# A change to a kernel

A Trainium2 kernel in raw Bass. Each change is traced through the code before it is run; then its result is given, and at the end why.

## The inputs

From the reference program:

~~~python
kernel_name = 'mk_perceiver_d1_seqx_r2_d4f21a'
~~~

The reference program's inputs, by name, type and shape:

~~~text
x: float32 [1, 512, 512]
ctx_768: float32 [1, 8192, 384]
L0_xattn_Wq: float32 [512, 512]
L0_xattn_bq: float32 [512]
L0_xattn_Wk: float32 [384, 512]
L0_xattn_bk: float32 [512]
L0_xattn_Wv: float32 [384, 512]
L0_xattn_bv: float32 [512]
L0_xattn_Wo: float32 [512, 512]
L0_xattn_bo: float32 [512]
L0_attn_Wq: float32 [512, 512]
L0_attn_Wk: float32 [512, 512]
L0_attn_Wv: float32 [512, 512]
L0_attn_Wo: float32 [512, 512]
L0_ffn_gate_w: float32 [512, 8]
L0_ffn_gate_b: float32 [8]
L0_ffn_w1: float32 [8, 512, 2048]
L0_ffn_b1: float32 [8, 2048]
L0_ffn_w2: float32 [8, 2048, 512]
L0_ffn_b2: float32 [8, 512]
~~~

## The kernel

This version passes the check below. Parts that the changes do not touch are left out, as marked.

~~~python
import numpy as np
import concourse.bass as bass
from concourse import mybir
from contextlib import ExitStack
F32 = mybir.dt.float32
F32R = mybir.dt.float32r
I32 = mybir.dt.int32
ALU = mybir.AluOpType
ACT = mybir.ActivationFunctionType
AX = mybir.AxisListType
P = 128
T, C, CK = 512, 512, 384
N = 8192
H, D = 16, 32
NT = T // P
NC = C // P
NK = CK // P
G, HG = NC, P // D
EPS = 1e-5
E, HID = 8, 2048
KB = 512
# ... lines 22 to 24 left out
RING = 4
def bank(ps, i, n=512):
    return ps[:, i * 512:i * 512 + n]
def next_place(nc):
    return (nc.sbuf_base + 31) // 32 * 32
# ... lines 30 to 44 stand in the diff
        for t in tiles:
            dve.bn_stats(self.stats[:, t, :], src[:, t, :]).then_inc(self.stats_done, 1)
        for t in tiles:
            dve.wait_ge(self.stats_done, before * NT + t + 1)
            dve.bn_aggr(self.mv[:, t, :], self.stats[:, t, :]).then_inc(self.mv_done, 1)
    def scalar_roots(self, act, before):
        act.wait_ge(self.mv_done, before * NT + NT)
        act.activation(self.std[:, :], self.mv[:, :, 1], ACT.Sqrt, bias=self.eps[:, 0:1]).then_inc(self.std_done, 1)
    def vector_normalise(self, dve, before, src, dst):
        dve.wait_ge(self.std_done, before + 1)
        dve.reciprocal(self.rstd[:, :], self.std[:, :]).then_inc(self.rstd_done, 1)
        dve.wait_ge(self.rstd_done, before + 1)
        for t in range(NT):
            dve.tensor_scalar(dst[:, t, :], src[:, t, :], self.mv[:, t, 0:1], self.rstd[:, t:t + 1],
                              ALU.subtract, ALU.mult).then_inc(self.xn_done, 1)
# ... lines 60 to 71 left out
    def scalar_keep(self, act, before, dst):
        for k in range(1, NC, 2):
            act.wait_ge(self.turned, before * NC + k + 1)
            act.copy(dst[:, k, :], bank(self.ps, k)).then_inc(self.act_kept, 1)
# ... lines 76 to 82 stand in the diff
        def sb(ctx, name, shape, dt=F32):
            return ctx.enter_context(nc.sbuf_tensor(name, shape, dt))
        def sem(ctx, name):
            return ctx.enter_context(nc.semaphore(name))
        qs = wide[:, :, :].rearrange("p (j g) t -> p j g t", j=HG)
        qf = x1
        wk = [sb(outer, f"wk_{x}", [P, NK, C], F32R) for x in "hl"]
        wv = [sb(outer, f"wv_{x}", [P, NK, C], F32R) for x in "hl"]
        craw = sb(outer, "ctx_raw", [P, NK, KB])
        dacc_at = next_place(nc)
        dacc = sb(outer, "den_acc", [P, G, HG, T])
        ctxT = d["ctxT"].rearrange("(k p) n -> p k n", p=P)
        with ExitStack() as ctx:
            ks_at = next_place(nc)
            ks = sb(ctx, "k_stack", [P, G, HG, KB], F32R)
            khl = [sb(ctx, f"k_split{i}", [P, 2, KB], F32R) for i in range(2)]
# ... lines 99 to 102 left out
            pr = [sb(ctx, f"probs{i}", [P, HG, T]) for i in range(RING - 1)] + [x1]
# ... lines 104 to 124 left out
            with nc.Block() as block:
# ... lines 126 to 140 left out
                    def stack(b, g):
                        sp.wait_ge(kl_kept, b * G + g + 1)
                        for j in range(HG):
                            for half in range(2):
                                sp.dma_start(ks[64 * half:64 * half + 64, g, j, :].bitcast(F32),
                                             khl[g % 2][D * j:D * j + D, :, :].bitcast(F32)).then_inc(k_stacked[g], 16)
# ... lines 147 to 373 left out
                def _(dve):
# ... lines 375 to 410 left out
                    def blocks(it, first=False, last=False):
                        for par in range(2):
                            b = it * 2 + par
                            end = last and par == 1
                            for i in range(U):
# ... lines 416 to 427 left out
                                if c == 2:
# ... lines 429 to 432 left out
                                    else:
                                        if not (first and par == 0 and g == 1):
                                            dve.wait_ge(o_kept, b * G + g - 1)
                                        keep_o(b, g - 1, n - 2)
                    blocks(0, first=True)
                    with dve.Fori(1, NB // 2 - 1) as it:
                        blocks(it)
# ... lines 440 to 446 stand in the diff
        def sb(name, shape, dt=F32):
            return ctx.enter_context(nc.sbuf_tensor(name, shape, dt))
        def sem(name):
            return ctx.enter_context(nc.semaphore(name))
        wk, wv = sb("g_wk", [P, NK, C]), sb("g_wv", [P, NK, C])
        cx = sb("g_ctx", [P, NK, KB])
        kb, vb = sb("g_k", [P, G, KB]), sb("g_v", [P, CB, C])
        c_in, k_made, v_made, kv_kept, stored = \
            [sem(n) for n in ("g_c_in", "g_k_made", "g_v_made", "g_kv_kept", "g_stored")]
        ctxT = d["ctxT"].rearrange("(k p) n -> p k n", p=P)
# ... lines 457 to 485 left out
            def _(pool):
                pool.memset(even[:, :], 1.0 / N)
            @block.scalar
            def _(act):
                with act.Fori(0, NB) as b:
                    act.wait_ge(stored, b * 32 + 32)
                    for g in range(G):
                        act.wait_ge(k_made, b * G + g + 1)
                        act.activation(kb[:, g, :], bank(ps, g), ACT.Identity, bias=s.bk[:, g:g + 1])\
                           .then_inc(kv_kept, 1)
            @block.vector
            def _(dve):
                with dve.Fori(0, NB) as b:
                    dve.wait_ge(stored, b * 32 + 32)
                    for c in range(CB):
                        dve.wait_ge(v_made, b * CB + c + 1)
                        dve.tensor_copy(vb[:, c, :], bank(ps, 4 + c)).then_inc(kv_kept, 1)
def general_heads(s, d, kT_d, v_d, even, oacc):
    nc, ps = s.nc, s.ps
    o_d, m_d = [nc.dram_tensor(n, (C, T), F32).ap() for n in ("o_d", "mean_d")]
    CLAMP = 10000.0
    NS = N // 512
    with ExitStack() as ctx:
        def sb(name, shape, dt=F32):
            return ctx.enter_context(nc.sbuf_tensor(name, shape, dt))
        def sem(name):
            return ctx.enter_context(nc.semaphore(name))
        q, k, v = sb("g_qh", [D, P]), sb("g_kh", [D, N]), sb("g_vh", [P, N // P, D])
        sc, eq, pT = sb("g_sc", [P, N]), sb("g_eq", [P, N]), sb("g_pT", [P, N // P, P])
        ot, mt = sb("g_ot", [D, P]), sb("g_mt", [D, P])
        own, flag, mx, nmx = sb("g_own", [P, 1]), sb("g_flag", [P, 1]), sb("g_mx", [P, 1]), sb("g_nmx", [P, 1])
        den, rden = sb("g_den", [P, 1]), sb("g_rden", [P, 1])
        mean, om = [eq[:, i * G * T:(i + 1) * G * T].rearrange("p (g t) -> p g t", g=G) for i in range(2)]
# ... lines 519 to 573 left out
            def _(pool):
                pool.memset(mt[:, :], 0.0).then_inc(stored, 32)
            @block.scalar
            def _(act):
                with act.Fori(0, H) as h:
                    with act.Fori(0, NT) as t:
                        r = h * NT + t
                        act.wait_ge(max_done, r + 1)
                        act.activation(sc[:, :], sc[:, :], ACT.Exp, bias=nmx[:, 0:1], accum_out=den[:, 0:1])\
                           .then_inc(e_done, 1)
# ... lines 584 to 621 left out
def general_cross(s, d, oacc):
    nc = s.nc
    kT_d, v_d = nc.dram_tensor("kT_d", (C, N), F32).ap(), nc.dram_tensor("v_d", (N, C), F32).ap()
# ... lines 625 to 631 stand in the diff
            return ctx.enter_context(nc.sbuf_tensor(name, shape, dt))
        def sem(name):
# ... lines 634 to 642 stand in the diff
        wo_in, xb_in = sem("wo_in"), sem("xb_in")
        wide_b = (E * HID // P, E * C // P)
        braw = [sb(f"bias_{i}", [P, n]) for i, n in enumerate(wide_b)]
# ... lines 646 to 654 stand in the diff
                sp.dma_start(wo[:, :, :], d["Wo"].rearrange("(k p) n -> p k n", p=P)).then_inc(wo_in, 16)
                sp.dma_start(bo[:, :], d["bo"].partition_broadcast(P)).then_inc(xb_in, 16)
                sp.dma_start(x[:, :, :], d["x"].rearrange("(t p) c -> p t c", p=P)).then_inc(xb_in, 16)
# ... lines 658 to 669 left out
            def _(pe):
# ... lines 671 to 676 left out
                for g in range(G):
                    pe.wait_ge(o_ready, g + 1)
                    for t in range(NT):
                        last = pe.matmul(bank(ps, 4 + t), on[:, g, t * P:t * P + P], wo[:, g, :],
# ... lines 681 to 691 stand in the diff
                for i in range(2):
                    pool.wait_ge(bias_high, i + 1)
                    pool.tensor_tensor(bl[i][:, :], braw[i][:, :], bh[i][:, :].bitcast(F32), ALU.subtract)\
                        .then_inc(bias_low, 1)
            @block.vector
            def _(dve):
                for g in range(G):
                    dve.wait_ge(den_made, g + 1)
# ... lines 700 to 721 stand in the diff
                    act.wait_ge(div_done, g + 1)
                    act.activation(on[:, g, :], on[:, g, :], ACT.Identity, bias=s.bv[:, g:g + 1])\
                       .then_inc(o_ready, 1)
# ... lines 725 to 730 stand in the diff
        def sb(name, shape, dt=F32):
            return ctx.enter_context(nc.sbuf_tensor(name, shape, dt))
        def sem(name):
            return ctx.enter_context(nc.semaphore(name))
        wo = sb("wo_x", [P, NC, C])
        bo = sb("bo_x", [P, C])
        x = sb("x_again", [P, NT, C])
        loaded, o_ready, y_made, out_sum = [sem(n) for n in ("f_loaded", "o_ready", "y_made", "out_sum")]
        with nc.Block() as block:
            @block.sync
            def _(sp):
                sp.dma_start(wo[:, :, :], d["Wo"].rearrange("(k p) n -> p k n", p=P)).then_inc(loaded, 16)
                sp.dma_start(bo[:, :], d["bo"].partition_broadcast(P)).then_inc(loaded, 16)
                sp.dma_start(x[:, :, :], d["x"].rearrange("(t p) c -> p t c", p=P)).then_inc(loaded, 16)
# ... lines 745 to 754 left out
            def _(dve):
                for t in range(NT):
                    dve.wait_ge(y_made, t + 1)
                    dve.wait_ge(out_sum, t + 1)
                    dve.tensor_tensor(x_out[:, t, :], x[:, t, :], bank(ps, t), ALU.add)
            @block.scalar
            def _(act):
                for g in range(G):
                    act.activation(oacc[:, g, :], oacc[:, g, :], ACT.Identity, bias=s.bv[:, g:g + 1])\
                       .then_inc(o_ready, 1)
            @block.gpsimd
            def _(pool):
# ... lines 767 to 773 stand in the diff
            return ctx.enter_context(nc.sbuf_tensor(name, shape, dt))
# ... lines 775 to 798 stand in the diff
        tot = sum(width)
# ... lines 800 to 814 stand in the diff
                for half, part in enumerate((qh, ql)):
                    src = part[D * j:D * j + D, g:g + 2, :].bitcast(F32).rearrange("p g t -> p (g t)")
                    eng.dma_start(qs[64 * half:64 * half + 64, j, g:g + 2, :].bitcast(F32)
                                  .rearrange("p g t -> p (g t)"),
                                  src.unsqueeze(1).broadcast_to([D, 2, 2 * T])).then_inc(q_in[g // 2], 16)
        def stack_k(eng, g):
            eng.wait_ge(kl_done, g + 2)
            for j in range(HG):
                for half in range(2):
                    eng.dma_start(ks[64 * half:64 * half + 64, j, g:g + 2, :].bitcast(F32)
                                  .rearrange("p g t -> p (g t)"),
                                  khl[D * j:D * j + D, :, g:g + 2, :].bitcast(F32)
                                  .rearrange("p s g t -> p s (g t)")).then_inc(k_in[g // 2], 16)
# ... lines 828 to 834 stand in the diff
                    for i in range(2):
                        if g == 0:
                            pe.wait_ge(wl_done, i + 1)
# ... lines 838 to 844 left out
                for t in range(NT):
                    pe.wait_ge((ql_done, kl_done)[t % 2], t // 2 + 1)
                    for k in range(NC):
                        for m, (a, b) in enumerate(parts):
                            last = pe.matmul(bank(ps, t), xnT[b][:, k, t * P:t * P + P], (wh, wl)[a][2][:, k, :],
                                             start=(k == 0 and m == 0), stop=(k == NC - 1 and m == 2))
# ... lines 851 to 858 stand in the diff
                       .then_inc(xl_kept, 1)
                for g in range(G):
                    dve.wait_ge(proj, 2 * g + 1)
# ... lines 862 to 866 left out
                    dve.tensor_tensor(ql[:, g, :], qf[:, g, :], qh[:, g, :].bitcast(F32), ALU.subtract)\
                       .then_inc(ql_done, 1)
                    dve.wait_ge(k_step, g + 1)
                    dve.tensor_tensor(khl[:, 1, g, :], bank(ps, 2 * g + 1), khl[:, 0, g, :].bitcast(F32),
# ... lines 871 to 882 stand in the diff
                    act.wait_ge(proj, 2 * g + 2)
                    act.copy(khl[:, 0, g, :], bank(ps, 2 * g + 1)).then_inc(k_step, 1)
                for t in range(NT):
                    act.wait_ge(proj, 2 * G + t + 1)
# ... lines 887 to 892 stand in the diff
            def _(pool):
                for i in range(3):
                    pool.wait_ge(wh_done, i + 1)
                    pool.tensor_tensor(wl[i][:, :, :], w[i][:, :, :], wh[i][:, :, :].bitcast(F32), ALU.subtract)\
                        .then_inc(wl_done, 1)
# ... lines 898 to 911 stand in the diff
                stack_q(sp, 2)
                stack_k(sp, 2)
            @block.tensor
            def _(pe):
                def scores(h):
# ... lines 917 to 924 left out
                def turn(h):
# ... lines 926 to 930 left out
                    for c in range(NT):
                        for t in range(c, NT):
                            at = 1536 + tfirst[c] + (t - c) * P
# ... lines 934 to 966 left out
            def _(dve):
                def finish(h):
                    dve.wait_ge(e_done, h * NT + NT)
                    dve.reciprocal(rden[:, h, :], den[:, h, :]).then_inc(r_done, 1)
                    dve.wait_ge(r_done, h + 1)
                    for t in (0, 1, 3):
                        p = sc[h % SR][:, kept[t]:kept[t] + width[t]]
                        dve.tensor_scalar(p, p, rden[:, h, t:t + 1], None, ALU.mult).then_inc(n_done, 1)
# ... lines 975 to 1005 left out
                keep_o(G - 1)
                for t in range(NT):
# ... lines 1008 to 1014 stand in the diff
                    g, j = h // HG, h % HG
                    act.wait_ge(t_made, h + 1)
                    if h >= 2 * HG and h % HG == 0:
                        act.wait_ge(o_made, h // HG - 1)
# ... lines 1019 to 1021 left out
                for h in range(H):
                    act.wait_ge(nm_done, h + 1)
                    for t in range(NT):
                        p = sc[h % SR][:, kept[t]:kept[t] + width[t]]
                        act.activation(p, p, ACT.Exp, bias=nmx[:, h, t:t + 1],
                                       accum_out=den[:, h, t:t + 1]).then_inc(e_done, 1)
# ... lines 1028 to 1031 left out
            def _(pool):
                def scale(h):
# ... lines 1034 to 1037 left out
                for h in range(H):
                    if h >= SR:
                        pool.wait_ge(m_done, (h - SR + 1) * NT)
                    pool.tensor_scalar(bias[h % SR][:, :], strip[:, :], 2.0 ** (-8.0 / H * (h + 1)), None, ALU.mult)\
                        .then_inc(bias_done, 1)
                    if h >= 2:
# ... lines 1044 to 1049 stand in the diff
    HC = HID // 512
    TILES = T // P + E
    with ExitStack() as ctx:
        def sb(name, shape, dt=F32):
            return ctx.enter_context(nc.sbuf_tensor(name, shape, dt))
        def sem(name):
            return ctx.enter_context(nc.semaphore(name))
# ... lines 1057 to 1068 left out
        wh = [sb(f"wsplit_h{i}", [P, 4, 512], F32R) for i in range(HC)]
        wl = [sb(f"wsplit_l{i}", [P, 4, 512], F32R) for i in range(HC)]
        wh_done, wl_done, w2_used, h_made = [sem(n) for n in ("wh_done", "wl_done", "w2_used", "h_made")]
# ... lines 1072 to 1085 left out
        with ExitStack() as rc:
            def rb(name, shape, dt=F32):
                return rc.enter_context(nc.sbuf_tensor(name, shape, dt))
# ... lines 1089 to 1107 left out
            step, lg_made, shifted, exped, rank_made, oh_ready, put_done, slots_made, cleared = \
                [rc.enter_context(nc.semaphore(n)) for n in ("r_step", "lg_made", "shifted", "exped", "rank_made",
# ... lines 1110 to 1164 left out
                def _(pool):
                    pool.memset(brow[:, :].bitcast(F32), 0.0)
                    pool.memset(pick[:, :].bitcast(F32), 0.0).then_inc(cleared, 1)
                    pool.wait_ge(cleared, 1)
                    pool.memset(pick[0:2, :].bitcast(F32), 1.0)
# ... lines 1170 to 1256 left out
        with ExitStack() as ec:
            def eb(name, shape, dt=F32):
                return ec.enter_context(nc.sbuf_tensor(name, shape, dt))
            def esem(name):
                return ec.enter_context(nc.semaphore(name))
# ... lines 1262 to 1445 left out
DEN_MIN, DEN_MAX = 1e-6, 1e20
def layer(nc, d, out):
    s = Stage()
    s.nc = nc
    with ExitStack() as ctx:
        def sb(name, shape, dt=F32):
            return ctx.enter_context(nc.sbuf_tensor(name, shape, dt))
        s.ps = ctx.enter_context(nc.psum_tensor("psum", [P, 4096], F32))
        s.ident = sb("ident", [P, P])
        s.cols = sb("cols", [P, 12])
        s.bq, s.bk, s.bv = s.cols[:, 0:4], s.cols[:, 4:8], s.cols[:, 8:12]
        s.eps = sb("eps", [P, 1])
        s.ones = sb("ones", [P, P])
# ... lines 1459 to 1464 stand in the diff
        wide = attention.enter_context(nc.sbuf_tensor("wide", [P, 16, 512], F32R))
        s.w = [nc.alloc_sbuf_tensor_at(f"w{n}_s", [P, NC, C], F32, offset=s.wide_at + 4 * i * NC * C)
               for i, n in enumerate("qkvo")]
        s.w_loaded = ctx.enter_context(nc.semaphore("s_loaded"))
# ... lines 1469 to 1480 stand in the diff
    import concourse.bacc as bacc
    from concourse.bass_utils import run_bass_kernel_spmd
    f = lambda n: np.asarray(inputs[n])
    col = lambda a: np.ascontiguousarray(a.reshape(-1, P).T)
    arrays = {
# ... lines 1486 to 1498 left out
        "iota_m": np.arange(P, dtype=np.float32) - P,
        "token": np.arange(1, T + 1, dtype=np.float32).reshape(NT, P).T.copy(),
        "marks": P * np.arange(T // P + 9, dtype=np.float32),
# ... lines 1502 to 1507 stand in the diff
    d = {n: nc.dram_tensor("in_" + n, a.shape, mybir.dt.from_np(a.dtype), kind="ExternalInput").ap()
         for n, a in arrays.items()}
    out = nc.dram_tensor("out", (T, C), F32, kind="ExternalOutput").ap()
# ... lines 1511 to 1513 left out
~~~

## The check

Each version is built for the chip and then run in the instruction-level simulator with its race detector on. The run must end, and the outputs must be finite and agree with the reference within bounds. A version can fail by a data race, a semaphore race, a deadlock, NaN or inf, wrong values, a read of memory that it has not written, or a refusal by the build. The simulator fills memory that was never written with NaN and refuses most reads of bytes that still belong to an earlier tile.

## Change 1, to the kernel above

~~~diff
--- before.py
+++ after.py
@@ -30,15 +30,15 @@
 class Stage:
     pass
 class LayerNorm:
-    def __init__(self, s, ctx):
+    def __init__(self, s, ctx, name="ln"):
         nc = s.nc
         self.ps, self.eps, self.ident = s.ps, s.eps, s.ident
         self.stats, self.mv, self.std, self.rstd = \
-            [ctx.enter_context(nc.sbuf_tensor("ln_" + n, shape, F32))
+            [ctx.enter_context(nc.sbuf_tensor(name + "_" + n, shape, F32))
              for n, shape in (("stats", [P, NT, 6]), ("mv", [P, NT, 2]), ("std", [P, NT]), ("rstd", [P, NT]))]
         (self.stats_done, self.mv_done, self.std_done, self.rstd_done, self.xn_done, self.turned, self.dve_kept,
          self.act_kept) = \
-            [ctx.enter_context(nc.semaphore("ln_" + n))
+            [ctx.enter_context(nc.semaphore(name + "_" + n))
              for n in ("stats_done", "mv_done", "std_done", "rstd_done", "xn_done", "turned", "dve_kept", "act_kept")]
     def vector_moments(self, dve, before, src, tile=None):
         tiles = range(NT) if tile is None else (tile,)
@@ -76,7 +76,7 @@
     def wait_kept(self, eng, before):
         eng.wait_ge(self.dve_kept, (before + 1) * NC // 2)
         eng.wait_ge(self.act_kept, (before + 1) * NC // 2)
-def cross_attention(s, d, wide, oacc, x1, bad):
+def cross_attention(s, d, wide, oacc, x1):
     nc, ps = s.nc, s.ps
     outer = ExitStack()
     with outer:
@@ -440,7 +440,7 @@
                     blocks(NB // 2 - 1, last=True)
                     dve.wait_ge(o_kept, NB * G - 1)
                     keep_o(NB - 1, G - 1, NB * U)
-        test_and_output(s, d, oacc, dacc, x1, bad)
+        test_and_output(s, d, oacc, dacc, x1)
 def general_keys_values(s, d, kT_d, v_d, even):
     nc, ps = s.nc, s.ps
     with ExitStack() as ctx:
@@ -625,7 +625,14 @@
     with nc.sbuf_tensor("g_even", [P, P], F32) as even:
         general_keys_values(s, d, kT_d, v_d, even)
         general_heads(s, d, kT_d, v_d, even, oacc)
-def test_and_output(s, d, oacc, dacc, x_out, bad):
+def sums(act, s, layer, g, junk, den, rden, o, junk_free):
+    at = (layer * G + g) * 3
+    for i, (src, scale) in enumerate(((den, 1.0), (rden, 1.0), (o, 0.0))):
+        if 3 * g + i:
+            act.wait_ge(junk_free, 3 * g + i)
+        act.activation(junk[:, :], src, ACT.Copy, scale=scale, accum_out=s.sums[:, at + i:at + i + 1])\
+           .then_inc(junk_free, 1)
+def test_and_output(s, d, oacc, dacc, x_out):
     nc, ps = s.nc, s.ps
     with ExitStack() as ctx:
         def sb(name, shape, dt=F32):
@@ -634,9 +641,7 @@
             return ctx.enter_context(nc.semaphore(name))
         rden = sb("rden", [P, G, T])
         on = sb("o_divided", [P, G, T])
-        low = sb("low", [P, G, T])
-        mid = sb("mid", [P, G, T])
-        okm = sb("ok_min", [P, 1])
+        junk = sb("junk", [P, T])
         wo = sb("wo_t", [P, NC, C])
         bo = sb("bo_t", [P, C])
         x = sb("x_t", [P, NT, C])
@@ -646,9 +651,8 @@
         bh = [sb(f"bias_h{i}", [P, n], F32R) for i, n in enumerate(wide_b)]
         bl = [sb(f"bias_l{i}", [P, n], F32R) for i, n in enumerate(wide_b)]
         bias_in, bias_high, bias_low = sem("bias_in"), sem("bias_high"), sem("bias_low")
-        den_made, rec_done, div_done, o_ready, low_done, mid_done, min_done, sum_made, y_made, out_sum = \
-            [sem(n) for n in ("den_made", "rec_done", "div_done", "o_ready_t", "low_done", "mid_done",
-                              "min_done", "sum_made", "y_made_t", "out_sum_t")]
+        den_made, rec_done, div_done, o_ready, y_made, out_sum, junk_free = \
+            [sem(n) for n in ("den_made", "rec_done", "div_done", "o_ready_t", "y_made_t", "out_sum_t", "junk_free")]
         with nc.Block() as block:
             @block.sync
             def _(sp):
@@ -681,11 +685,8 @@
                                          start=(g == 0), stop=(g == G - 1))
                         if g == G - 1:
                             last.then_inc(y_made, 1)
-                pe.wait_ge(min_done, 1)
-                pe.matmul(ps[:, 0:1], s.ones[:, :], okm[:, :], start=True, stop=True).then_inc(sum_made, 1)
             @block.gpsimd
             def _(pool):
-                pool.tensor_scalar(mid[:, :, :], oacc[:, :, :], 0.0, 0.0, ALU.mult, ALU.is_equal).then_inc(mid_done, 1)
                 pool.wait_ge(xb_in, 32)
                 for t in range(NT):
                     pool.tensor_tensor(x[:, t, :], x[:, t, :], bo[:, :], ALU.add).then_inc(out_sum, 1)
@@ -700,22 +701,10 @@
                     dve.reciprocal(rden[:, g, :], bank(ps, g)).then_inc(rec_done, 1)
                     dve.wait_ge(rec_done, g + 1)
                     dve.tensor_tensor(on[:, g, :], oacc[:, g, :], rden[:, g, :], ALU.mult).then_inc(div_done, 1)
-                for g in range(G):
-                    dve.tensor_scalar(low[:, g, :], bank(ps, g), DEN_MIN, None, ALU.is_ge).then_inc(low_done, 1)
-                for g in range(G):
-                    dve.wait_ge(low_done, g + 1)
-                    dve.scalar_tensor_tensor(low[:, g, :], bank(ps, g), DEN_MAX, low[:, g, :], ALU.is_le,
-                                             ALU.mult).then_inc(low_done, 1)
-                dve.wait_ge(low_done, 2 * G)
-                dve.wait_ge(mid_done, 1)
-                dve.tensor_tensor_reduce(out=low[:, :, :], in0=low[:, :, :], in1=mid[:, :, :], scale=1.0, scalar=2.0,
-                                         op0=ALU.add, op1=ALU.min, accum_out=okm[:, :]).then_inc(min_done, 1)
                 for t in range(NT):
                     dve.wait_ge(y_made, t + 1)
                     dve.wait_ge(out_sum, t + 1)
                     dve.tensor_tensor(x_out[:, t, :], x[:, t, :], bank(ps, 4 + t), ALU.add)
-                dve.wait_ge(sum_made, 1)
-                dve.tensor_scalar(bad[:, :], ps[:, 0:1], 2.0 * P, None, ALU.is_lt)
             @block.scalar
             def _(act):
                 for g in range(G):
@@ -725,6 +714,8 @@
                 act.wait_ge(bias_in, 32)
                 for i in range(2):
                     act.copy(bh[i][:, :], braw[i][:, :]).then_inc(bias_high, 1)
+                for g in range(G):
+                    sums(act, s, 0, g, junk, bank(ps, g), rden[:, g, :], oacc[:, g, :], junk_free)
 def cross_output(s, d, oacc, x_out):
     nc, ps = s.nc, s.ps
     with ExitStack() as ctx:
@@ -767,7 +758,7 @@
                 pool.wait_ge(loaded, 48)
                 for t in range(NT):
                     pool.tensor_tensor(x[:, t, :], x[:, t, :], bo[:, :], ALU.add).then_inc(out_sum, 1)
-def self_attention(s, d, x, x_out):
+def self_attention(s, d, x, x_out, bad):
     nc, ps = s.nc, s.ps
     with ExitStack() as ctx:
         def sb(name, shape, dt=F32):
@@ -775,24 +766,264 @@
         def sem(name):
             return ctx.enter_context(nc.semaphore(name))
         w = s.w
-        strip = sb("strip", [P, T])
+        WIDTH = [T - P * c for c in range(NT)]
+        TOT = sum(WIDTH)
+        COL = (0, 512, 1024, 896)
         qs = sb("q_stack_s", [P, HG, G, T], F32R)
         ks = sb("k_stack_s", [P, HG, G, T], F32R)
         v = sb("v_s", [P, NT, C])
         qh, ql = sb("qh_s", [P, G, T], F32R), sb("ql_s", [P, G, T], F32R)
         khl = sb("khl_s", [P, 2, G, T], F32R)
+        xn_at = next_place(nc)
+        xn = sb("xn2", [P, NT, C])
+        qf = nc.alloc_sbuf_tensor_at("qf_s", [P, G, T], F32, offset=xn_at)
+        early_at = next_place(nc)
+        xnT = [sb(f"xnT2_{i}", [P, NC, T], F32R) for i in "hl"]
+        wh = [sb(f"w{n}_high", [P, NC, C], F32R) for n in "qkv"]
+        wl = [nc.alloc_sbuf_tensor_at(f"w{n}_low", [P, NC, C], F32R, offset=s.wide_at + 4 * i * NC * C)
+              for i, n in enumerate("qkv")]
+        pr = [nc.alloc_sbuf_tensor_at(f"probs_s{i}", [P, HG, TOT], F32, offset=early_at + 4 * i * HG * TOT)
+              for i in range(2)]
+        oT, rden, junk = sb("oT", [P, G, T]), [sb(f"rden_s{i}", [P, T]) for i in range(2)], sb("junk_s", [P, T])
+        causal = sb("causal", [P, 3, P])
+        okm, fine, limit = sb("ok_min", [P, 1]), sb("fine", [P, 6 * G]), sb("limit", [P, 6 * G])
+        (wh_done, wl_done, xh_kept, xl_kept, proj, q_step, k_step, ql_done, kl_done, v_kept, alibi_in, causal_in) = \
+            [sem(n) for n in ("wh_done_s", "wl_done_s", "xh_kept", "xl_kept", "s_proj", "q_step", "k_step_s",
+                              "ql_done_s", "kl_done_s", "v_kept_s", "alibi_in", "causal_in")]
+        q_in = [sem(f"q_in{g}") for g in range(G // 2)]
+        k_in = [sem(f"k_in{g}") for g in range(G // 2)]
+        (s_made, e_done, masked, den_made, o_made, r_done, o_kept, y_made, x_done, junk_free, min_done, fine_done,
+         sum_made) = \
+            [sem(n) for n in ("s_made", "e_done", "masked", "den_made_s", "o_made_s", "r_done", "o_kept_s", "y_made_s",
+                              "x_done_s", "junk_free_s", "min_done", "fine_done", "sum_made")]
+        def stack_q(eng, g):
+            eng.wait_ge(ql_done, g + 2)
+            for j in range(HG):
+                for first, part, copies in ((32, qh, 2), (96, ql, 1)):
+                    src = part[D * j:D * j + D, g:g + 2, :].bitcast(F32).rearrange("p g t -> p (g t)")
+                    if copies > 1:
+                        src = src.unsqueeze(1).broadcast_to([D, copies, 2 * T])
+                    eng.dma_start(qs[first:first + D * copies, j, g:g + 2, :].bitcast(F32)
+                                  .rearrange("p g t -> p (g t)"), src).then_inc(q_in[g // 2], 16)
+        def stack_k(eng, g):
+            eng.wait_ge(kl_done, g + 2)
+            for j in range(HG):
+                for first, parts in ((32, slice(0, 2)), (96, slice(0, 1))):
+                    n = parts.stop
+                    eng.dma_start(ks[first:first + D * n, j, g:g + 2, :].bitcast(F32)
+                                  .rearrange("p g t -> p (g t)"),
+                                  khl[D * j:D * j + D, parts, g:g + 2, :].bitcast(F32)
+                                  .rearrange("p s g t -> p s (g t)")).then_inc(k_in[g // 2], 16)
+        with nc.Block() as block:
+            @block.sync
+            def _(sp):
+                sp.dma_start(causal[:, :, :], d["causal"]).then_inc(causal_in, 16)
+                sp.dma_start(limit[:, :], d["limit"].partition_broadcast(P)).then_inc(causal_in, 16)
+                stack_q(sp, 0)
+                stack_q(sp, 2)
+                stack_k(sp, 2)
+            @block.gpsimd
+            def _(pool):
+                for rows, stack in (("alibi_q", qs), ("alibi_k", ks)):
+                    pool.dma_start(stack[0:32, :, :, :], d[rows]).then_inc(alibi_in, 16)
+                pool.wait_ge(s.ln.xn_done, 2 * NT)
+                for i in range(3):
+                    pool.wait_ge(wh_done, i + 1)
+                    pool.tensor_tensor(wl[i][:, :, :], w[i][:, :, :], wh[i][:, :, :].bitcast(F32), ALU.subtract)\
+                        .then_inc(wl_done, 1)
+                stack_k(pool, 0)
+            @block.tensor
+            def _(pe):
+                s.ln.tensor_turn(pe, 1, xn)
+                pe.wait_ge(xl_kept, NC)
+                parts = ((0, 0), (0, 1), (1, 0))
+                def project(g):
+                    for i in range(2):
+                        n = 0
+                        for a, b in parts:
+                            if g == 0 and a == 1:
+                                pe.wait_ge(wl_done, i + 1)
+                            for k in range(NC):
+                                last = pe.matmul(bank(ps, 2 * g + i), (wh, wl)[a][i][:, k, g * P:g * P + P],
+                                                 xnT[b][:, k, :], start=(n == 0), stop=(n == 3 * NC - 1))
+                                n += 1
+                        last.then_inc(proj, 1)
+                pe.wait_ge(wh_done, 2)
+                project(0)
+                project(1)
+                pe.wait_ge(wl_done, 3)
+                for t in range(NT):
+                    pe.wait_ge((ql_done, kl_done)[t % 2], t // 2 + 1)
+                    for k in range(NC):
+                        for m, (a, b) in enumerate(parts):
+                            last = pe.matmul(bank(ps, t), xnT[b][:, k, t * P:t * P + P], (wh, wl)[a][2][:, k, :],
+                                             start=(k == 0 and m == 0), stop=(k == NC - 1 and m == 2))
+                    last.then_inc(proj, 1)
+                project(2)
+                project(3)
+                def scores(h):
+                    if h % (2 * HG) == 0:
+                        pe.wait_ge(q_in[h // (2 * HG)], 128)
+                        pe.wait_ge(k_in[h // (2 * HG)], 128)
+                    if h >= 2:
+                        pe.wait_ge(e_done, h - 1)
+                    for c in range(NT):
+                        at = 1536 * (h % 2) + COL[c]
+                        last = pe.matmul(ps[:, at:at + WIDTH[c]], ks[:, h % HG, h // HG, c * P:c * P + P],
+                                         qs[:, h % HG, h // HG, c * P:T], start=True, stop=True)
+                    last.then_inc(s_made, 1)
+                def over_keys(g, out, stationary):
+                    for c in range(NT):
+                        for j in range(HG):
+                            h = g * HG + j
+                            at = COL[c]
+                            last = pe.matmul(ps[D * j:D * j + D, out * 512 + c * P:out * 512 + T], stationary(c, h),
+                                             pr[g % 2][:, j, at:at + WIDTH[c]], start=(c == 0), stop=(c == NT - 1),
+                                             tile_position=(0, D * j), skip_group_check=True)
+                    return last
+                def weighted(g):
+                    pe.wait_ge(masked, g * HG + HG)
+                    if g:
+                        pe.wait_ge(o_kept, g)
+                        pe.wait_ge(junk_free, 3 * g - 2)
+                    over_keys(g, 7, lambda c, h: s.ones[:, 0:D]).then_inc(den_made, 1)
+                    over_keys(g, 6, lambda c, h: v[:, c, h * D:h * D + D]).then_inc(o_made, 1)
+                pe.wait_ge(alibi_in, 32)
+                pe.wait_ge(v_kept, NT)
+                scores(0)
+                pe.wait_ge(ql_done, 3)
+                pe.wait_ge(kl_done, 3)
+                scores(1)
+                pe.wait_ge(ql_done, G)
+                pe.wait_ge(kl_done, G)
+                for h in range(H):
+                    if h + 2 < H:
+                        scores(h + 2)
+                    if h and h % HG == 0:
+                        weighted(h // HG - 1)
+                weighted(G - 1)
+                for g in range(G):
+                    pe.wait_ge(o_kept, g + 1)
+                    for t in range(NT):
+                        last = pe.matmul(bank(ps, t), oT[:, g, t * P:t * P + P], w[3][:, g, :],
+                                         start=(g == 0), stop=(g == G - 1))
+                        if g == G - 1:
+                            last.then_inc(y_made, 1)
+                pe.wait_ge(min_done, 1)
+                pe.matmul(ps[:, 4 * 512:4 * 512 + 1], s.ones[:, :], okm[:, :], start=True, stop=True)\
+                  .then_inc(sum_made, 1)
+            @block.vector
+            def _(dve):
+                s.ln.vector_moments(dve, 1, x)
+                s.ln.vector_normalise(dve, 1, x, xn)
+                for k in range(NC):
+                    dve.wait_ge(xh_kept, k + 1)
+                    dve.tensor_tensor(xnT[1][:, k, :], bank(ps, k), xnT[0][:, k, :].bitcast(F32), ALU.subtract)\
+                       .then_inc(xl_kept, 1)
+                for g in range(G):
+                    n = 2 * g + (NT if g >= 2 else 0)
+                    dve.wait_ge(proj, n + 1)
+                    dve.tensor_scalar(qf[:, g, :], bank(ps, 2 * g), float(D) ** -0.5, None, ALU.mult)\
+                       .then_inc(q_step, 1)
+                    dve.wait_ge(q_step, 2 * g + 1)
+                    dve.tensor_copy(qh[:, g, :], qf[:, g, :]).then_inc(q_step, 1)
+                    dve.wait_ge(q_step, 2 * g + 2)
+                    dve.tensor_tensor(ql[:, g, :], qf[:, g, :], qh[:, g, :].bitcast(F32), ALU.subtract)\
+                       .then_inc(ql_done, 1)
+                    dve.wait_ge(k_step, g + 1)
+                    dve.tensor_tensor(khl[:, 1, g, :], bank(ps, 2 * g + 1), khl[:, 0, g, :].bitcast(F32),
+                                      ALU.subtract).then_inc(kl_done, 1)
+                def finish(g):
+                    dve.wait_ge(den_made, g + 1)
+                    if g >= 2:
+                        dve.wait_ge(junk_free, 3 * (g - 2) + 2)
+                    dve.reciprocal(rden[g % 2][:, :], bank(ps, 7)).then_inc(r_done, 1)
+                    dve.wait_ge(r_done, g + 1)
+                    dve.wait_ge(o_made, g + 1)
+                    dve.tensor_tensor(oT[:, g, :], bank(ps, 6), rden[g % 2][:, :], ALU.mult).then_inc(o_kept, 1)
+                dve.wait_ge(causal_in, 32)
+                for h in range(H):
+                    dve.wait_ge(e_done, h + 1)
+                    p = pr[h // HG % 2][:, h % HG, :]
+                    wide_p = p.rearrange("p (a b) -> p a b", b=128)[:, 0:9:4, :]
+                    rest = p[:, COL[3]:COL[3] + P]
+                    dve.scalar_tensor_tensor(wide_p, wide_p, BIG, causal[:, :, :], ALU.min, ALU.mult)
+                    dve.scalar_tensor_tensor(rest, rest, BIG, causal[:, 0, :], ALU.min, ALU.mult).then_inc(masked, 1)
+                    if h % HG == 1 and h > HG:
+                        finish(h // HG - 1)
+                finish(G - 1)
+                for t in range(NT):
+                    dve.wait_ge(y_made, t + 1)
+                    dve.tensor_tensor(x_out[:, t, :], x[:, t, :], bank(ps, t), ALU.add).then_inc(x_done, 1)
+                    dve.wait_ge(x_done, t + 1)
+                    s.ln.vector_moments(dve, 2, x_out, t)
+                    if t == 0:
+                        dve.wait_ge(junk_free, 3 * G)
+                        dve.tensor_tensor(fine[:, :], s.sums[:, :], limit[:, :], ALU.is_le).then_inc(fine_done, 1)
+                        dve.wait_ge(fine_done, 1)
+                        dve.tensor_reduce(okm[:, :], fine[:, :], AX.X, ALU.min).then_inc(min_done, 1)
+                dve.wait_ge(sum_made, 1)
+                dve.tensor_scalar(bad[:, :], ps[:, 4 * 512:4 * 512 + 1], float(P), None, ALU.is_lt)
+            @block.scalar
+            def _(act):
+                act.wait_ge(s.w_loaded, 64)
+                act.copy(wh[0][:, :, :], w[0][:, :, :]).then_inc(wh_done, 1)
+                s.ln.scalar_roots(act, 1)
+                act.copy(wh[1][:, :, :], w[1][:, :, :]).then_inc(wh_done, 1)
+                for k in range(NC):
+                    act.wait_ge(s.ln.turned, NC + k + 1)
+                    act.copy(xnT[0][:, k, :], bank(ps, k)).then_inc(xh_kept, 1)
+                act.copy(wh[2][:, :, :], w[2][:, :, :]).then_inc(wh_done, 1)
+                for g in range(2):
+                    act.wait_ge(proj, 2 * g + 2)
+                    act.copy(khl[:, 0, g, :], bank(ps, 2 * g + 1)).then_inc(k_step, 1)
+                for t in range(NT):
+                    act.wait_ge(proj, 4 + t + 1)
+                    act.copy(v[:, t, :], bank(ps, t)).then_inc(v_kept, 1)
+                for g in range(2, G):
+                    act.wait_ge(proj, NT + 2 * g + 2)
+                    act.copy(khl[:, 0, g, :], bank(ps, 2 * g + 1)).then_inc(k_step, 1)
+                def test(g):
+                    act.wait_ge(r_done, g + 1)
+                    act.wait_ge(o_kept, g + 1)
+                    sums(act, s, 1, g, junk, bank(ps, 7), rden[g % 2][:, :], oT[:, g, :], junk_free)
+                for h in range(H):
+                    act.wait_ge(s_made, h + 1)
+                    if h >= 2 * HG:
+                        act.wait_ge(o_made, h // HG - 1)
+                    act.activation(pr[h // HG % 2][:, h % HG, :], ps[:, 1536 * (h % 2):1536 * (h % 2) + TOT], ACT.Exp)\
+                       .then_inc(e_done, 1)
+                    if h % HG == 2 and h > HG:
+                        test(h // HG - 1)
+                test(G - 1)
+def general_self(s, d, x, x_out):
+    nc, ps = s.nc, s.ps
+    with ExitStack() as ctx:
+        def sb(name, shape, dt=F32):
+            return ctx.enter_context(nc.sbuf_tensor(name, shape, dt))
+        def sem(name):
+            return ctx.enter_context(nc.semaphore(name))
+        w = s.w
+        ln = LayerNorm(s, ctx, "lng")
+        w_again = sem("Gw_again")
+        strip = sb("Gstrip", [P, T])
+        qs = sb("Gq_stack_s", [P, HG, G, T], F32R)
+        ks = sb("Gk_stack_s", [P, HG, G, T], F32R)
+        v = sb("Gv_s", [P, NT, C])
+        qh, ql = sb("Gqh_s", [P, G, T], F32R), sb("Gql_s", [P, G, T], F32R)
+        khl = sb("Gkhl_s", [P, 2, G, T], F32R)
         early = ctx.enter_context(ExitStack())
         def eb(name, shape, dt=F32):
             return early.enter_context(nc.sbuf_tensor(name, shape, dt))
         xn_at = next_place(nc)
-        xn = eb("xn2", [P, NT, C])
-        qf = nc.alloc_sbuf_tensor_at("qf_s", [P, G, T], F32, offset=xn_at)
-        xnT = [eb(f"xnT2_{i}", [P, NC, T], F32R) for i in "hl"]
-        wh = [eb(f"w{n}_high", [P, NC, C], F32R) for n in "qkv"]
-        wl = [nc.alloc_sbuf_tensor_at(f"w{n}_low", [P, NC, C], F32R, offset=s.wide_at + 4 * i * NC * C)
+        xn = eb("Gxn2", [P, NT, C])
+        qf = nc.alloc_sbuf_tensor_at("Gqf_s", [P, G, T], F32, offset=xn_at)
+        xnT = [eb(f"GxnT2_{i}", [P, NC, T], F32R) for i in "hl"]
+        wh = [eb(f"Gw{n}_high", [P, NC, C], F32R) for n in "qkv"]
+        wl = [nc.alloc_sbuf_tensor_at(f"Gw{n}_low", [P, NC, C], F32R, offset=s.wide_at + 4 * i * NC * C)
               for i, n in enumerate("qkv")]
-        wh_done, wl_done, xh_kept, xl_kept = [sem(n) for n in ("wh_done_s", "wl_done_s", "xh_kept", "xl_kept")]
-        strip_in = sem("strip_in")
+        wh_done, wl_done, xh_kept, xl_kept = [sem("G" + n) for n in ("wh_done_s", "wl_done_s", "xh_kept", "xl_kept")]
+        strip_in = sem("Gstrip_in")
         first = [0, P, 512, 1024]
         width = [P * (t + 1) for t in range(NT)]
         kept = [sum(width[:t]) for t in range(NT)]
@@ -800,15 +1031,15 @@
         tfirst = [0, 1024, 512, 512 + 256]
         twidth = [T - P * c for c in range(NT)]
         tkept = [sum(twidth[:c]) for c in range(NT)]
-        proj = sem("s_proj")
-        q_step, k_step, ql_done, kl_done = [sem(n) for n in ("q_step", "k_step_s", "ql_done", "kl_done_s")]
-        v_kept = sem("v_kept_s")
-        q_in = [sem(f"q_in{g}") for g in range(G // 2)]
-        k_in = [sem(f"k_in{g}") for g in range(G // 2)]
+        proj = sem("Gs_proj")
+        q_step, k_step, ql_done, kl_done = [sem("G" + n) for n in ("q_step", "k_step_s", "ql_done", "kl_done_s")]
+        v_kept = sem("Gv_kept_s")
+        q_in = [sem(f"Gq_in{g}") for g in range(G // 2)]
+        k_in = [sem(f"Gk_in{g}") for g in range(G // 2)]
         bias_done, s_made, m_done, nm_done, e_done, r_done, n_done, np_done = \
-            [sem(n) for n in ("bias_done", "s_made", "m_done", "nm_done", "e_done", "r_done", "n_done", "np_done")]
+            [sem("G" + n) for n in ("bias_done", "s_made", "m_done", "nm_done", "e_done", "r_done", "n_done", "np_done")]
         t_made, t_kept_a, t_kept_d, o_made, o_kept, y_made, x_done = \
-            [sem(n) for n in ("t_made", "t_kept_a", "t_kept_d", "o_made_s", "o_kept_s", "y_made_s", "x_done_s")]
+            [sem("G" + n) for n in ("t_made", "t_kept_a", "t_kept_d", "o_made_s", "o_kept_s", "y_made_s", "x_done_s")]
         def stack_q(eng, g):
             eng.wait_ge(ql_done, g + 2)
             for j in range(HG):
@@ -828,7 +1059,7 @@
         with nc.Block() as block:
             @block.tensor
             def _(pe):
-                s.ln.tensor_turn(pe, 1, xn)
+                ln.tensor_turn(pe, 0, xn)
                 pe.wait_ge(xl_kept, NC)
                 parts = ((0, 0), (0, 1), (1, 0))
                 for g in range(G):
@@ -851,8 +1082,8 @@
                     last.then_inc(proj, 1)
             @block.vector
             def _(dve):
-                s.ln.vector_moments(dve, 1, x)
-                s.ln.vector_normalise(dve, 1, x, xn)
+                ln.vector_moments(dve, 0, x)
+                ln.vector_normalise(dve, 0, x, xn)
                 for k in range(NC):
                     dve.wait_ge(xh_kept, k + 1)
                     dve.tensor_tensor(xnT[1][:, k, :], bank(ps, k), xnT[0][:, k, :].bitcast(F32), ALU.subtract)\
@@ -871,12 +1102,12 @@
                                       ALU.subtract).then_inc(kl_done, 1)
             @block.scalar
             def _(act):
-                act.wait_ge(s.w_loaded, 64)
+                act.wait_ge(w_again, 64)
                 act.copy(wh[0][:, :, :], w[0][:, :, :]).then_inc(wh_done, 1)
-                s.ln.scalar_roots(act, 1)
+                ln.scalar_roots(act, 0)
                 act.copy(wh[1][:, :, :], w[1][:, :, :]).then_inc(wh_done, 1)
                 for k in range(NC):
-                    act.wait_ge(s.ln.turned, NC + k + 1)
+                    act.wait_ge(ln.turned, k + 1)
                     act.copy(xnT[0][:, k, :], bank(ps, k)).then_inc(xh_kept, 1)
                 act.copy(wh[2][:, :, :], w[2][:, :, :]).then_inc(wh_done, 1)
                 for g in range(G):
@@ -887,6 +1118,9 @@
                     act.copy(v[:, t, :], bank(ps, t)).then_inc(v_kept, 1)
             @block.sync
             def _(sp):
+                for i, n in enumerate("qkvo"):
+                    sp.dma_start(w[i][:, :, :],
+                                 d[f"W{n}T_s"].rearrange("(k p) n -> p k n", p=P)).then_inc(w_again, 16)
                 sp.dma_start(strip[:, :], d["strip"]).then_inc(strip_in, 16)
                 stack_q(sp, 0)
             @block.gpsimd
@@ -898,14 +1132,14 @@
                 stack_k(pool, 0)
         early.close()
         SR = 4
-        sc = [sb(f"scores{i}", [P, tot]) for i in range(SR)]
-        pT = [nc.alloc_sbuf_tensor_at("probsT0", [P, HG, tot], F32, offset=s.wide_at), sb("probsT1", [P, HG, tot])]
-        bias = [sb(f"bias{i}", [P, T]) for i in range(SR)]
-        mx = sb("mx", [P, H, NT])
-        nmx = sb("nmx", [P, H, NT])
-        den = sb("den", [P, H, NT])
-        rden = sb("rden_s", [P, H, NT])
-        oT = sb("oT", [P, G, T])
+        sc = [sb(f"Gscores{i}", [P, tot]) for i in range(SR)]
+        pT = [nc.alloc_sbuf_tensor_at("GprobsT0", [P, HG, tot], F32, offset=s.wide_at), sb("GprobsT1", [P, HG, tot])]
+        bias = [sb(f"Gbias{i}", [P, T]) for i in range(SR)]
+        mx = sb("Gmx", [P, H, NT])
+        nmx = sb("Gnmx", [P, H, NT])
+        den = sb("Gden", [P, H, NT])
+        rden = sb("Grden_s", [P, H, NT])
+        oT = sb("GoT", [P, G, T])
         with nc.Block() as block:
             @block.sync
             def _(sp):
@@ -1008,7 +1242,9 @@
                     dve.wait_ge(y_made, t + 1)
                     dve.tensor_tensor(x_out[:, t, :], x[:, t, :], bank(ps, t), ALU.add).then_inc(x_done, 1)
                     dve.wait_ge(x_done, t + 1)
-                    s.ln.vector_moments(dve, 2, x_out, t)
+                    ln.vector_moments(dve, 1, x_out, t)
+                dve.wait_ge(ln.mv_done, 2 * NT)
+                dve.tensor_copy(s.ln.mv[:, :, :], ln.mv[:, :, :])
             @block.scalar
             def _(act):
                 def keep(h):
@@ -1044,6 +1280,7 @@
                         scale(h - 2)
                 scale(H - 2)
                 scale(H - 1)
+BIG = 3.0e38
 NEG = -3.0e38
 def feed_forward(s, d, x, out):
     nc, ps = s.nc, s.ps
@@ -1459,6 +1696,7 @@
         s.ln = LayerNorm(s, ctx)
         x1 = sb("x1", [P, NT, C])
         bad = sb("bad", [P, 1], I32)
+        s.sums = sb("sums_tested", [P, 6 * G])
         d["qT_d"] = nc.dram_tensor("qT_d", (C, T), F32).ap()
         attention = ctx.enter_context(ExitStack())
         s.wide_at = next_place(nc)
@@ -1469,12 +1707,14 @@
         s.b1_d, s.b2_d = [nc.dram_tensor(n, (2, E, m), F32).ap() for n, m in (("b1_d", HID), ("b2_d", C))]
         s.bias_out = ctx.enter_context(nc.semaphore("bias_out"))
         with nc.sbuf_tensor("o_acc", [P, G, T], F32) as oacc:
-            cross_attention(s, d, wide, oacc, x1, bad)
-            is_bad = nc.values_load(bad[0:1, 0:1], min_val=0, max_val=1)
-            with nc.If(is_bad > 0):
+            cross_attention(s, d, wide, oacc, x1)
+        self_attention(s, d, x1, x1, bad)
+        is_bad = nc.values_load(bad[0:1, 0:1], min_val=0, max_val=1)
+        with nc.If(is_bad > 0):
+            with nc.sbuf_tensor("o_acc_g", [P, G, T], F32) as oacc:
                 general_cross(s, d, oacc)
                 cross_output(s, d, oacc, x1)
-        self_attention(s, d, x1, x1)
+            general_self(s, d, x1, x1)
         attention.close()
         feed_forward(s, d, x1, out)
 def kernel(**inputs):
@@ -1502,6 +1742,18 @@
     }
     for n in "qkvo":
         arrays[f"W{n}T_s"] = np.ascontiguousarray(f(f"L0_attn_W{n}").T)
+    slope = np.exp2(-8.0 / H * (np.arange(H) + 1)).astype(np.float32)
+    cut = lambda a: (a.view(np.uint32) & np.uint32(0xffff0000)).view(np.float32)
+    thirds = [cut(slope)]
+    thirds.append(cut(slope - thirds[0]))
+    thirds.append(slope - thirds[0] - thirds[1])
+    rows = np.stack(thirds)[:, :, None] * np.ones((1, 1, T), np.float32)
+    at = np.broadcast_to(np.arange(T, dtype=np.float32), (3, H, T))
+    for name, top, low in (("alibi_q", rows, -at), ("alibi_k", at, rows)):
+        both = np.concatenate([top, low, np.zeros((26, H, T), np.float32)])
+        arrays[name] = np.ascontiguousarray(both.reshape(32, G, HG, T).transpose(0, 2, 1, 3))
+    arrays["causal"] = np.ascontiguousarray(np.broadcast_to(np.triu(np.ones((P, P), np.float32))[:, None], (P, 3, P)))
+    arrays["limit"] = np.array([[1e20, 1e6, 0.0]] * G + [[1e37, 1e25, 0.0]] * G, np.float32).reshape(-1)
     dist = np.arange(P)[:, None] + (T - P) - np.arange(T)[None, :]
     arrays["strip"] = np.where(dist >= 0, -dist, NEG).astype(np.float32)
     nc = bacc.Bacc("TRN2", target_bir_lowering=False, num_devices=1, dynamic_dma_scratch_size=8192)
~~~

### Trace

1. Hunks in order.
- `LayerNorm` takes a name prefix.
- `cross_attention` and `test_and_output` lose `bad`.
- `sums` is new: three ACT copies per group with `accum_out` into `s.sums`, paced by `junk_free`.
- `test_and_output` drops `low`, `mid`, `okm` and the sum matmul, and gains `junk`.
- `self_attention` is rewritten: transposed scores, alibi rows in partitions 0-31 of the stacks, exp without a max, a causal multiply, denominators in bank 7, outputs in bank 6, then the test.
- The old version becomes `general_self`, with G names and its own LayerNorm; it reloads `w`.
- `layer` allocates `s.sums` and moves the `If` after the fast path.
- The host adds `alibi_q`, `alibi_k`, `causal` and `limit`.

2. `test_and_output`: does ACT read a den bank while another engine is in it? ACT reaches `sums` after `div_done` 1..4. Each `div_done` follows the reciprocal of bank g, which follows `den_made`. PE and DVE then use banks 4-7 only. The removed matmul into `ps[:, 0:1]` went together with its `min_done` and `sum_made` waits, and `low_done` and `mid_done` have no waiter left. Junk writes wait for 1, 2, ..., 11, each on ACT's own earlier copy. PSUM sources are legal for ScalarE.

3. Space. Persistent tensors with padding: 512+64+32+512+96+32+32+32+8192+32+96 = 9632, and `wide` adds 32768, giving 42400. The fast path takes 65536 (stacks) + 8192 + 16384 + 16384 + 8192 (xn) + 16384 + 24576 + 8192 (oT) + 4096 + 2048 + 1536 + 224 = 171744. The total is 214144 bytes. From 224 KiB less the 8192 of scratch, 221184 remain, so about 7 KB is spare. `general_self` has the old size plus a small LayerNorm, and `o_acc_g` is closed before it.

4. Overlay: `pr` is 2 * 4 * 1280 * 4 = 40960 bytes at `early_at`, where `xnT` (16384) and `wh` (24576) also give 40960. Can exp 0 overwrite `wh` while a projection reads it? `s_made` 1 comes from scores(0), issued after project(3), and the Trainium skill's TensorE page says matmuls complete in program order. Pool's reads of `wh` precede `wl_done` 3, on which PE waited. `wl` overwrites `w[0..2]` only, after ACT's `wh_done`; `w[3]` stays.

5. Projection counts. project(0) and project(1) bring `proj` to 4, the v tiles to 8, project(2) to 10, project(3) to 12. ACT waits 2 and 4, then 5..8, then 10 and 12. DVE waits 1, 3, 9, 11. All match. Bank t for v is freed by `ql_done` 1, `kl_done` 1, `ql_done` 2, `kl_done` 2, one for each of banks 0..3.

6. Stacks. Each `stack_q` or `stack_k` issues 4 * 2 DMAs, 128 increments, as awaited. Destination partition 32+2d+s pairs qh[d] with part s of k; 96+d pairs ql[d] with kh[d]. That is the three-product split. Rows 0-31 come from Pool, with F32 DRAM into F32R; the skill's DMA page makes this a cast, allowed from GpSimd only, and Pool issues it. The values are 8-bit slope pieces and integers up to 511, which suit a reduced mantissa. All 32 rows are defined, 26 of them zero. Their product is slope * key - slope * query, the old bias.

7. Score banks. Offsets 0, 512, 1024, 896 with widths 512, 384, 256, 128 tile 0..1279 with no gap and no crossing: banks 0-2 for even h, 3-5 for odd. scores(0) follows `v_kept` 4. scores(1) waits for `ql_done` 3 and `kl_done` 3, which free banks 4 and 5. scores(2) waits `e_done` 1; scores(8) waits `e_done` 7 and the second stacks; scores(15) waits `e_done` 14. SP's `stack_k(sp, 2)` waits `kl_done` 4, which depends on project(3) alone, so nothing circles.

8. Main loop by hand. PE at h=4 issues scores(6) and weighted(0), which waits `masked` 4. DVE runs finish(0) after mask 5, and ACT test(0) after exp 6. ACT exp 8 waits `o_made` 1, already issued at h=4. PE at h=8 waits `masked` 8, `o_kept` 1 and `junk_free` 1, the copy that read bank 7. At h=12 it waits 12, 2 and 4. exp 12 needs `o_made` 2 from h=8. finish(2) waits `junk_free` 2, the read of `rden[0]`. The last weighted waits 16, 3 and 7. No cycle appears.

9. Bank 7 is read by DVE and ACT. test(g) waits `r_done` g+1, so the reciprocal is over. The next reciprocal follows `den_made`, whose matmuls waited on that ACT copy. Bank 6 is DVE's only. The four column tiles write different quadrants, each with `start` at c=0 over all 512 columns, and the zero region is per quadrant, so later c accumulate correctly.

10. Is the mask aligned? Keys lie on partitions, queries along the row; `triu` keeps query >= key. The slice `0:9:4` gives columns 0, 512, 1024, and `rest` is 896..1023: the four diagonal blocks. `masked` rises on the second DVE instruction only; that queue is strict FIFO, and the pieces are disjoint.

11. Can exp overflow? Head 0 has slope 0.707; a masked key 127 past its query adds 89.8, above ln of the fp32 maximum, 88.7. So an inf can be written to `pr`. The next access is `ALU.min` with `BIG` and a multiply by 0, giving 0 before any matmul. A multiply alone would give NaN; the min closes it. Allowed positions have nonpositive bias. Whether the simulator objects to an intermediate inf cannot be read here; outputs stay finite.

12. Test end. All 24 columns of `s.sums` are written: 12 earlier, 12 before `junk_free` 12. A finite o times 0 sums to 0, and 0 <= 0. Ordinary denominators stay below 1e20 and 1e37, their reciprocals below 1e6 and 1e25. `okm` is 1, the sum 128, `bad` 0. Bank 4 was freed by `e_done` 16, which PE holds through `masked` 16. The y matmuls take banks 0-3, likewise free.

13. `x1` is overwritten in place before the `If`. Does the general path need the old value? `cross_output` rebuilds it from `d["x"]`, and w is reloaded. Moments 2 go to `s.ln`, as the later stage had them; the general path copies `mv`. No stale read remains.

14. Weighing: no race, cycle or unwritten read was found. The riskiest new access is the exp output that can overflow, closed by `scalar_tensor_tensor(wide_p, wide_p, BIG, ..., ALU.min, ALU.mult)`. Next is ACT's read of bank 7, closed by `pe.wait_ge(junk_free, 3 * g - 2)`. The forecast is a pass, with the intermediate inf as the main residual risk.

Verdict before the run: it passes the check (chance of passing: 77 in 100).

### Result

The version produced NaN or inf.

~~~text
NonfiniteError: dt.float32@psum_set:[[4096, 128], [1, 1280]]_acted has 248 nonfinite elements, 0.1513671875%
~~~

## Why change 1 failed

Another version passed the same check. Against the failing version (the hunks that bear on the fault; 6 others are left out):

~~~diff
--- before.py
+++ after.py
@@ -882,7 +890,7 @@
                                              tile_position=(0, D * j), skip_group_check=True)
                     return last
                 def weighted(g):
-                    pe.wait_ge(masked, g * HG + HG)
+                    pe.wait_ge(e_done, g * HG + HG)
                     if g:
                         pe.wait_ge(o_kept, g)
                         pe.wait_ge(junk_free, 3 * g - 2)
@@ -943,12 +951,12 @@
                     dve.tensor_tensor(oT[:, g, :], bank(ps, 6), rden[g % 2][:, :], ALU.mult).then_inc(o_kept, 1)
                 dve.wait_ge(causal_in, 32)
                 for h in range(H):
-                    dve.wait_ge(e_done, h + 1)
-                    p = pr[h // HG % 2][:, h % HG, :]
-                    wide_p = p.rearrange("p (a b) -> p a b", b=128)[:, 0:9:4, :]
-                    rest = p[:, COL[3]:COL[3] + P]
-                    dve.scalar_tensor_tensor(wide_p, wide_p, BIG, causal[:, :, :], ALU.min, ALU.mult)
-                    dve.scalar_tensor_tensor(rest, rest, BIG, causal[:, 0, :], ALU.min, ALU.mult).then_inc(masked, 1)
+                    dve.wait_ge(s_made, h + 1)
+                    at = 1536 * (h % 2)
+                    starts = ps[:, at:at + TOT].rearrange("p (a b) -> p a b", b=P)[:, 0:9:4, :]
+                    rest = ps[:, at + COL[3]:at + COL[3] + P]
+                    dve.tensor_tensor(starts, starts, causal[:, :, :], ALU.add)
+                    dve.tensor_tensor(rest, rest, causal[:, 0, :], ALU.add).then_inc(masked, 1)
                     if h % HG == 1 and h > HG:
                         finish(h // HG - 1)
                 finish(G - 1)
@@ -988,7 +996,7 @@
                     act.wait_ge(o_kept, g + 1)
                     sums(act, s, 1, g, junk, bank(ps, 7), rden[g % 2][:, :], oT[:, g, :], junk_free)
                 for h in range(H):
-                    act.wait_ge(s_made, h + 1)
+                    act.wait_ge(masked, h + 1)
                     if h >= 2 * HG:
                         act.wait_ge(o_made, h // HG - 1)
                     act.activation(pr[h // HG % 2][:, h % HG, :], ps[:, 1536 * (h % 2):1536 * (h % 2) + TOT], ACT.Exp)\
@@ -1280,7 +1288,6 @@
                         scale(h - 2)
                 scale(H - 2)
                 scale(H - 1)
-BIG = 3.0e38
 NEG = -3.0e38
 def feed_forward(s, d, x, out):
     nc, ps = s.nc, s.ps
@@ -1752,7 +1762,7 @@
     for name, top, low in (("alibi_q", rows, -at), ("alibi_k", at, rows)):
         both = np.concatenate([top, low, np.zeros((26, H, T), np.float32)])
         arrays[name] = np.ascontiguousarray(both.reshape(32, G, HG, T).transpose(0, 2, 1, 3))
-    arrays["causal"] = np.ascontiguousarray(np.broadcast_to(np.triu(np.ones((P, P), np.float32))[:, None], (P, 3, P)))
+    arrays["causal"] = np.ascontiguousarray(np.broadcast_to(np.tril(np.full((P, P), -1e30, np.float32), -1)[:, None], (P, 3, P)))
     arrays["limit"] = np.array([[1e20, 1e6, 0.0]] * G + [[1e37, 1e25, 0.0]] * G, np.float32).reshape(-1)
     dist = np.arange(P)[:, None] + (T - P) - np.arange(T)[None, :]
     arrays["strip"] = np.where(dist >= 0, -dist, NEG).astype(np.float32)
~~~

The message names a run of 1280 `ps` columns on 128 partitions, printed without an offset, with the suffix `_acted`. That is the shape read by `act.activation(..., ps[:, 1536 * (h % 2):1536 * (h % 2) + TOT], ACT.Exp)`, and the missing offset fits an even head. Exp ran on raw scores before any mask.

In the four diagonal blocks, keys up to 127 past their query carry a positive bias of slope times distance. Head 0 has slope 0.7071, so distance 127 adds 89.8. The fp32 exp overflows above about 88.7, and a positive query-key product lets shorter distances overflow too. Head 0 is the likely head, since the next even head's bias reaches only about 44.9. The 248 elements are 0.15137% of 128 * 1280.

The clamp `BIG` with `ALU.min` and the multiply by `causal` come one instruction too late for a check on the activation's own result.

The repair adds -1e30 to masked entries in PSUM with `dve.tensor_tensor(starts, starts, causal[:, :, :], ALU.add)` and makes ACT wait on `masked`. `weighted` then waits on `e_done`. Exp of those entries is 0, so the overflow is cured, not silenced.

By the code's arithmetic, a chip would turn the inf into `BIG` and then 0, so only the checker objects (not run). The rule comes from the message, which reports the activation's own result and not an output of the kernel.

The trace in hindsight. Step 11 reached the right instruction and the right overflow, then closed it on the wrong ground: "The next access is `ALU.min` with `BIG` and a multiply by 0". That shows only that the consumer's arithmetic turns the inf into 0. The step left open whether the simulator objects to an intermediate inf, and fell back on "outputs stay finite". The message shows that it does object: the result of the exp is itself checked, before anything reads `pr`.

The step also counted the bias alone and left out the query-key product, so it understated how many entries overflow. With the bias alone only distances 126 and 127 pass 88.7, which is 3 pairs per block and 12 in all. The reported 248 needs the score added.

Step 14 kept the inf as residual risk but named the clamp as the line that closes it. The order `e_done`, then mask, in the printed DVE loop showed that no clamp stood before the exp. The other recounted numbers, in the space sum, the projection counts and the head loop, hold.

To carry over. When a change drops the row maximum or moves a causal mask after `ACT.Exp`, bound the exp's input over masked positions as well, score included. Under a check that rejects inf on the way, a later clamp does not close an overflow.
